# A change to a kernel

A Trainium2 kernel in raw Bass. Each change is traced through the code before it is run; then its result is given, and at the end why.

## The inputs

The reference program's inputs, by name, type and shape:

~~~text
x: float32 [4, 512, 512]
ctx_1024: float32 [4, 512, 256]
L0_attn_Wq: float32 [512, 512]
L0_attn_Wk: float32 [512, 512]
L0_attn_Wv: float32 [512, 512]
L0_attn_Wo: float32 [512, 512]
L0_attn_splat_positions: float32 [16, 8, 32]
L0_attn_splat_directions: float32 [16, 8, 32]
L0_attn_splat_log_scales: float32 [16, 8]
L0_attn_splat_log_amplitudes: float32 [16, 8]
L0_attn_directional_strength: float32 []
L0_attn_gsa_strength: float32 []
L0_xattn_in_proj_w: float32 [512, 256]
L0_xattn_conv_w: float32 [512, 4]
L0_xattn_conv_b: float32 [512]
L0_xattn_x_proj_w: float32 [48, 512]
L0_xattn_dt_proj_w: float32 [512, 16]
L0_xattn_dt_proj_b: float32 [512]
L0_xattn_A_log: float32 [512, 16]
L0_xattn_D: float32 [512]
L0_ffn_w_gate_up: float32 [4096, 512]
L0_ffn_w_proj: float32 [512, 2048]
~~~

## The kernel

This version passes the check below. Parts that the changes do not touch are left out, as marked.

~~~python
from contextlib import ExitStack
import concourse.bass as bass
from concourse import mybir
F32 = mybir.dt.float32
F32R = mybir.dt.float32r
BF16 = mybir.dt.bfloat16
F16 = mybir.dt.float16
ALU = mybir.AluOpType
ACT = mybir.ActivationFunctionType
AX_X = mybir.AxisListType.X
P = 128
B, S, H = 4, 512, 512
NH, D, NS = 16, 32, 8
DM, DI, DS, DR, DC = 256, 512, 16, 16, 4
HID = 4 * H
GS = 64
KT = H // P
KC = DM // P
NG = NH * D // P
HG = P // D
# ... lines 21 to 24 left out
LN_EPS = 1e-5
RMS_EPS = 2.0 ** -23
F_RING = 3
def decoder_layer(nc, x, ctx_in, Wq, Wk, Wv, Wo, pos, dirs, log_scales, log_amps, dir_strength,
                  gsa_strength, in_proj, conv_w, conv_b, x_proj, dt_proj, dt_bias, A_log, D_skip,
                  w_gu, w_proj, out):
    with ExitStack() as stack:
        def sb(name, shape, dt=F32):
            return stack.enter_context(nc.sbuf_tensor(name, shape, dt))
        def sem(name):
            return stack.enter_context(nc.semaphore(name))
        def dram(name, shape, dt=F32):
            return nc.dram_tensor(name, shape, dt, kind="Internal").ap()
        qk_parts = dram("qk_parts", (B, 2, 2, H, S))
# ... lines 39 to 42 left out
        ps = stack.enter_context(nc.psum_tensor("ps", [P, 8, 512], F32))
# ... lines 44 to 47 left out
        ident = sb("ident", [P, P])
        identb = sb("identb", [P, P], BF16)
        ones = sb("ones", [P, D])
# ... lines 51 to 53 left out
        head_mask = sb("head_mask", [P, NH, D])
        par = sb("par", [P, 16])
        convw = sb("convw", [P, KT, DC])
        chan = sb("chan", [P, 3, KT])
# ... lines 58 to 63 stand in the diff
        dA = sb("dA", [P, 2, 2, S])
# ... lines 65 to 69 left out
        X1 = sb("X1", [P, KT, H])
        XA = sb("XA", [P, KT, S])
        V = sb("V", [P, KT, H])
        XHL = V[:, :, :].bitcast(F16).rearrange("p k (z s) -> p z k s", z=2)
        QS = [sb(f"QS{i}", [P, HG, S], F32R) for i in range(2)]
# ... lines 75 to 80 stand in the diff
        SG = QAK[:, 0:2, :]
        HT = QAK[:, 2:4, :]
        SQ = QAK[:, 4, :]
        MX = sb("MX", [P, 2, KT, HG])
        BR = sb("BR", [HG, S], F32R)
        RD = sb("RD", [P, S])
# ... lines 87 to 89 left out
        BST = sb("BST", [P, KT, 6])
        MV = sb("MV", [P, KT, 2])
        VE = sb("VE", [P, KT])
        RS = sb("RS", [P, KT])
        KSUM = sb("KSUM", [P, 2])
        spare = sb("spare", [P, 1])
        s_par, s_const, s_consta, s_setup_pe = sem("s_par"), sem("s_const"), sem("s_consta"), sem("s_setup_pe")
        s_setup, s_setup_act, s_pool, s_W = sem("s_setup"), sem("s_setup_act"), sem("s_pool"), sem("s_W")
        s_bounce = sem("s_bounce")
        s_wt = [sem(f"s_wt{i}") for i in range(2)]
        s_wev_abs = sem("s_wev_abs")
        s_wb, s_qc, s_qr, s_wtr, s_wev = sem("s_wb"), sem("s_qc"), sem("s_qr"), sem("s_wtr"), sem("s_wev")
        s_wst = [sem(f"s_wst{i}") for i in range(2)]
        s_x, s_fill, s_ev, s_q32, s_hi, s_lo = (sem(n) for n in ("s_x", "s_fill", "s_ev", "s_q32", "s_hi", "s_lo"))
# ... lines 104 to 111 stand in the diff
        s_op, s_r1, s_st, s_mv, s_ve, s_rs, s_lnx = (sem(n) for n in (
            "s_op", "s_r1", "s_st", "s_mv", "s_ve", "s_rs", "s_lnx"))
        s_z, s_gate, s_yt, s_r2, s_x2t, s_xh, s_xl = (sem(n) for n in (
            "s_z", "s_gate", "s_yt", "s_r2", "s_x2t", "s_xh", "s_xl"))
        s_gu = [sem(f"s_gu{i}") for i in range(2)]
        s_wp = [sem(f"s_wp{i}") for i in range(2)]
        s_gp, s_up, s_sg, s_h, s_hh, s_hl, s_sq, s_acc, s_dn = (sem(n) for n in (
            "s_gp", "s_up", "s_sg", "s_h", "s_hh", "s_hl", "s_sq", "s_acc", "s_dn"))
        s_rms, s_ms, s_inv, s_r3, s_out = (sem(n) for n in ("s_rms", "s_ms", "s_inv", "s_r3", "s_out"))
# ... lines 121 to 153 left out
        def since(engine, semaphore, count):
            if type(count) is not int or count > 0:
                engine.wait_ge(semaphore, count)
# ... lines 157 to 163 left out
        def tile_halves(t):
            return early[t - EARLY_FROM:t - EARLY_FROM + 1] if t >= EARLY_FROM else []
        def fill_halves(r):
            return [late[PROJ_PLACES.index(r)]] if r in PROJ_PLACES else []
        def slot_halves(j):
# ... lines 169 to 175 stand in the diff
            def load_small():
# ... lines 177 to 201 left out
            def load_bc(bb, n):
# ... lines 203 to 205 left out
                rows = bc_rows[bb].rearrange("(z n) s -> z n s", z=2)[:, n, :]
                sp.dma_start(BC[:, n % 2, :, :], rows.partition_broadcast(P)).then_inc(s_bc[n % 2], 16)
            def store_bc(bb):
                sp.wait_ge(s_xdc, bb + 1)
                sp.dma_start(bc_rows[bb], XD[DR:DR + 2 * DS, :]).then_inc(s_bcw, 16)
# ... lines 211 to 221 stand in the diff
                        sp.dma_start(dst[D * r:D * r + D, :, :].bitcast(F32), src).then_inc(s_stack[i], 16)
# ... lines 223 to 226 left out
            def attention_phase(b):
                for r in range(2 * KT):
                    load_next_bc(b, fill_halves(r))
# ... lines 230 to 243 stand in the diff
            def ffn_phase(b, last):
# ... lines 245 to 305 left out
        def _(pool):
            def dBu(bb, n, a):
                g = half(bb, n, a)
                pool.wait_ge(s_du, bb + 1)
                pool.wait_ge(s_bc[n % 2], 16 * (DS // 2) * bb + 16 * (n // 2 + 1))
                if type(bb) is not int or bb > 0 or n > 0:
                    pool.wait_ge(s_yacc, g - 1)
# ... lines 313 to 320 stand in the diff
                pool.wait_ge(s_yacc, g)
                ya = YA[:, 2 * a:2 * a + 2, :]
                nc.gpsimd.tensor_tensor(ya, ya, ST[:, a, :, :], ALU.add).then_inc(s_yacc, 1)
            def attention_phase(b):
                places = [h for r in range(4 * KT) for h in fill_halves(r)]
                places += [h for j in range(NG) for chunk in slot_halves(j) for h in chunk]
                assert places == late
                for i, (n, a) in enumerate(late):
                    dBu(b, n, a)
                    if i > 0:
                        add_y(b, *late[i - 1])
                add_y(b, *late[-1])
                rstd(b, 0)
# ... lines 334 to 339 stand in the diff
                    dst = RD[:, :] if t == 0 else SQ
                    nc.gpsimd.tensor_tensor(dst, HT[:, t % 2, :], HT[:, t % 2, :], ALU.mult).then_inc(s_sq, 1)
                    pool.wait_ge(s_sq, NT * b + t + 1)
                    if t == 0:
# ... lines 344 to 352 stand in the diff
            made = [0]
            def link(ins):
                made[0] += 1
                ins.then_inc(s_pool, 1)
                pool.wait_ge(s_pool, made[0])
# ... lines 358 to 369 left out
            link(nc.gpsimd.affine_select(out=head_mask[:, :, :], in_=head_mask[:, :, :], compare_op=ALU.is_ge, fill=0.0,
                                         base=0, pattern=[[-NS, NH], [0, D]], channel_multiplier=1))
            nc.gpsimd.affine_select(out=head_mask[:, :, :], in_=head_mask[:, :, :], compare_op=ALU.is_ge, fill=0.0,
                                    base=NS - 1, pattern=[[NS, NH], [0, D]], channel_multiplier=-1).then_inc(s_const, 1)
# ... lines 374 to 392 left out
        def _(act):
            def exp_dA(bb, n, a):
# ... lines 395 to 398 left out
                for e in range(2):
# ... lines 400 to 411 stand in the diff
                    nc.scalar.copy(XP[:, e, :], bank).then_inc(s_xp, 1)
                    nc.scalar.activation(U[:, e, :], bank, ACT.Identity, bias=chan[:, 0, e:e + 1],
                                         scale=convw[:, e, DC - 1:DC]).then_inc(s_xp, 1)
            def prep_u(bb, e):
                act.wait_ge(s_cv, 3 * KT * bb + 3 * (e + 1))
                nc.scalar.activation(U[:, e, :], U[:, e, :], ACT.Silu).then_inc(s_u, 1)
# ... lines 418 to 426 left out
            def prep_softplus(bb):
# ... lines 428 to 430 left out
                nc.scalar.activation(DL[:, :, :], DL[:, :, :], ACT.Ln, bias=1.0).then_inc(s_ln, 1)
            def prep_skip(bb):
                act.wait_ge(s_u, KT * bb + KT)
                for e in range(KT):
                    nc.scalar.activation(YA[:, e, :], U[:, e, :], ACT.Copy, scale=chan[:, 2, e:e + 1]).then_inc(s_ya, 1)
            def bias_row(b, j):
                act.wait_ge(s_tm, NG * b + j + 1)
                since(act, s_brd, 16 * NG * b + 16 * j)
# ... lines 439 to 453 stand in the diff
                    nc.scalar.copy(PT[:, 0, u % 2, :], bank)
# ... lines 455 to 499 stand in the diff
                        if t > 2:
                            act.wait_ge(s_dn, NT * b + t - 2)
                        nc.scalar.copy(HL[:, (t - 1) % 2, :], HT[:, (t - 1) % 2, :]).then_inc(s_hh, 1)
                    if t < NT:
# ... lines 504 to 506 left out
                        nc.scalar.activation(SG[:, t % 2, :], ps[:, (2 * t) % F_RING, :], ACT.Silu).then_inc(s_sg, 1)
# ... lines 508 to 527 left out
            nc.scalar.activation(par[:, 10:11], par[:, 10:11], ACT.Exp, scale=-1.0).then_inc(s_setup_act, 1)
            act.wait_ge(s_setup, SETUP_MAX)
            nc.scalar.activation(lamp[0:NH, :], lamp[0:NH, :], ACT.Exp, bias=gsc[0:NH, 0:1]).then_inc(s_setup_act, 1)
            act.wait_ge(s_setup, SETUP_NORM)
            nc.scalar.activation(gsc[:, 4:6], gsc[:, 2:4], ACT.Sqrt).then_inc(s_setup_act, 1)
            act.wait_ge(s_setup_pe, 3)
            nc.scalar.copy(inT[:, 0, :], ps[:, 0, :])
            nc.scalar.copy(inT[:, 1, :], ps[:, 1, :])
# ... lines 536 to 541 stand in the diff
            prep_xd(0)
# ... lines 543 to 576 left out
        def _(dve):
            def scan_half(bb, n, a):
                g = half(bb, n, a)
                st = ST[:, a, :, :]
                flat = st.rearrange("p e s -> p (e s)")
                dve.wait_ge(s_dA, g + 1)
                dve.wait_ge(s_dBu, g + 1)
                nc.vector.tensor_tensor_scan(flat, dA[:, a, :, :].rearrange("p e s -> p (e s)"), flat, 0.0,
                                             ALU.mult, ALU.add).then_inc(s_scan, 1)
                dve.wait_ge(s_scan, g + 1)
                nc.vector.tensor_tensor(st, st, BC[:, n % 2, 1:2, :].broadcast_to((P, 2, S)), ALU.mult).then_inc(s_prod, 1)
# ... lines 588 to 595 left out
            def conv(bb, e):
                for k in range(DC - 2, -1, -1):
# ... lines 598 to 601 left out
                    nc.vector.scalar_tensor_tensor(out=U[:, e, s:S], in0=XP[:, e, 0:S - s], scalar=convw[:, e, k:k + 1],
                                                   in1=U[:, e, s:S], op0=ALU.mult, op1=ALU.add).then_inc(s_cv, 1)
            def relu_dt(bb, e):
                dve.wait_ge(s_abs, KT * bb + e + 1)
                nc.vector.tensor_scalar(DU[:, e, :], ps[:, F_RING, :], chan[:, 1, e:e + 1], 0.0, ALU.add, ALU.max).then_inc(s_rel, 1)
            def softplus_end(bb):
                dve.wait_ge(s_ln, bb + 1)
                dve.wait_ge(s_rel, KT * bb + KT)
                nc.vector.tensor_tensor(DL[:, :, :], DL[:, :, :], DU[:, :, :], ALU.add).then_inc(s_dl, 1)
# ... lines 611 to 630 stand in the diff
                    h, qt = i // KT, i % KT
# ... lines 632 to 665 stand in the diff
                                            ALU.min, ALU.mult).then_inc(s_gdir, 1)
                for z in range(2):
# ... lines 668 to 720 stand in the diff
                        nc.vector.tensor_tensor(HL[:, 2 + (t - 1) % 2, :], HT[:, (t - 1) % 2, :],
                                                HL[:, (t - 1) % 2, :].bitcast(F32), ALU.subtract).then_inc(s_hl, 1)
# ... lines 723 to 743 left out
                dve.wait_ge(s_rms, b + 1)
# ... lines 745 to 754 stand in the diff
                ins.then_inc(s_setup, 1)
                dve.wait_ge(s_setup, chain[0])
# ... lines 757 to 786 left out
            link(nc.vector.reciprocal(par[:, 9:11], par[:, 9:11]))
            link(nc.vector.tensor_copy(par[:, DIRS:DIRS + 1], par[:, 9:10]))
# ... lines 789 to 794 stand in the diff
            dve.wait_ge(s_const, 2)
            for h in range(HG):
# ... lines 797 to 838 left out
            attention_phase(B - 1)
            ffn_phase(B - 1, True)
# ... lines 841 to 852 stand in the diff
                        last = mm(ps[:, 4 + (2 + e) % 4, :], inT[:, k, e * P:(e + 1) * P], CT[:, k, :],
                                  start=(k == 0), stop=(k == KC - 1))
                    last.then_inc(s_ip, 1)
# ... lines 856 to 860 left out
            def prep_dt(bb, e):
# ... lines 862 to 865 left out
                mm(ps[:, F_RING, :], dtT[:, e * P:(e + 1) * P], XD[:, :], start=True, stop=True).then_inc(s_dt, 1)
            def max_scores(b, j, lo, hi):
# ... lines 868 to 873 stand in the diff
                    if n >= 2:
                        pe.wait_ge(s_mx, 16 * NG * b + n - 1)
                    if j > 0 and m == 0:
                        since(pe, s_br, NG * b + j)
                    mm(ps[:, n % 2, :], QS[i][0:3 * D, h, qt * P:(qt + 1) * P], KS[i][0:3 * D, h, :],
                       start=True, stop=True).then_inc(s_xs, 1)
            def transpose_max(b, j):
                pe.wait_ge(s_mx, 16 * NG * b + 16 * (j + 1))
                for qt in range(KT):
                    last = nc.tensor.transpose(ps[0:HG, 0, qt * P:(qt + 1) * P], MX[:, j % 2, qt, :], ident[:, :])
                last.then_inc(s_tm, 1)
            def values(b, j, kt):
# ... lines 886 to 894 stand in the diff
            def splat(b, u):
                j, z = u // 2, u % 2
                pe.wait_ge(s_q32, 2 * NG * b + u + 1)
                rows = slice(D * j, D * j + D)
# ... lines 899 to 901 left out
                mm(ps[rows, 2 + 2 * z, :], pos_bd[:, j, :], q32, start=False, stop=True, **tile)
                mm(ps[rows, 3 + 2 * z, :], dir_bd[:, j, :], q32, start=True, stop=True, **tile).then_inc(s_gsa, 1)
# ... lines 904 to 916 stand in the diff
                        last.then_inc(s_fill, 1)
                        continue
                    if r == KT:
                        pe.wait_ge(s_ev, 2 * KT * b + KT)
                    for k in range(KT):
                        if r < 2 * KT:
                            t = r - KT
                            last = mm(bank, XA[:, k, t * P:(t + 1) * P], W[:, 2, k, :], start=(k == 0), stop=(k == KT - 1))
                        else:
# ... lines 926 to 958 stand in the diff
                                pe.wait_ge(s_brd, 16 * NG * b + 16 * (j + 1))
                            for h in (2 * p, 2 * p + 1):
                                last = mm(ps[:, 2 + h, :], KS[i][0:3 * D + 1, h, kt * P:(kt + 1) * P],
# ... lines 962 to 973 stand in the diff
                        last = mm(ps[:, r, :], XA[:, j, r * P:(r + 1) * P], W[:, 3, j, :], start=(j == 0), stop=(j == NG - 1))
                    last.then_inc(s_op, 1)
            def down(b, t):
                pe.wait_ge(s_hl, NT * b + t + 1)
                pe.wait_ge(s_wp[t % 2], 16 * GU_USES * b + 16 * (t // 2 + 1))
                for r in range(KT):
                    for z in range(2):
                        last = mm(ps[:, 4 + r, :], HL[:, 2 * z + t % 2, r * P:(r + 1) * P], WP[:, t % 2, :],
                                  start=(t == 0 and z == 0), stop=(t == NT - 1 and z == 1))
# ... lines 983 to 988 stand in the diff
                for r in range(KT):
                    for e in range(KT):
                        last = nc.tensor.transpose(ps[:, r, e * P:(e + 1) * P], YA[:, e, r * P:(r + 1) * P], ident[:, :])
# ... lines 992 to 1001 stand in the diff
# ... lines 1002 to 1041 left out
            pe.wait_ge(s_setup, SETUP_SPLAT)
# ... lines 1043 to 1048 stand in the diff
                prep_dt(0, e)
# ... lines 1050 to 1070 left out
                ffn_phase(b, False)
# ... lines 1072 to 1078 stand in the diff
        'L0_xattn_conv_b', 'L0_xattn_x_proj_w', 'L0_xattn_dt_proj_w', 'L0_xattn_dt_proj_b', 'L0_xattn_A_log',
# ... lines 1080 to 1094 left out
~~~

## The check

Each version is built for the chip and then run in the instruction-level simulator with its race detector on. The run must end, and the outputs must be finite and agree with the reference within bounds. A version can fail by a data race, a semaphore race, a deadlock, NaN or inf, wrong values, a read of memory that it has not written, or a refusal by the build. The simulator fills memory that was never written with NaN and refuses most reads of bytes that still belong to an earlier tile.

## Change 1, to the kernel above

~~~diff
--- before.py
+++ after.py
@@ -58,6 +58,7 @@
         Aneg = sb("Aneg", [P, KT, DS])
         mhalf = sb("mhalf", [P, KT])
         POSSQ, NPD, NINV, AMP, DIRS, ONEMD, BL, ONEMB = range(8)
+        NONEMB = 11
         DL = sb("DL", [P, KT, S])
         DU = sb("DU", [P, KT, S])
         YA = sb("YA", [P, KT, S])
@@ -75,6 +76,7 @@
         KS = [sb(f"KS{i}", [P, HG, S], F32R) for i in range(2)]
         HL = QS[1]
         PT = sb("PT", [P, 2, HG, S])
+        QKP = PT[:, 1, :, :].bitcast(F32R)
         U = PT[:, 0, :, :]
         XP = PT[:, 1, :, :]
         QAK = sb("QAK", [P, 5, S])
@@ -104,8 +106,9 @@
         s_part = [sem(f"s_part{i}") for i in range(2)]
         s_gsa, s_dist, s_pj2, s_perp, s_gexp, s_gdir, s_aff = (sem(n) for n in (
             "s_gsa", "s_dist", "s_pj2", "s_perp", "s_gexp", "s_gdir", "s_aff"))
-        s_kat, s_ka, s_kv, s_kvm, s_nd, s_ndr, s_dg = (sem(n) for n in (
-            "s_kat", "s_ka", "s_kv", "s_kvm", "s_nd", "s_ndr", "s_dg"))
+        s_kat, s_ka, s_kv, s_kvm, s_den, s_rden, s_num = (sem(n) for n in (
+            "s_kat", "s_ka", "s_kv", "s_kvm", "s_den", "s_rden", "s_num"))
+        s_lnd, s_wrd = sem("s_lnd"), sem("s_wrd")
         s_stack = [sem(f"s_stack{i}") for i in range(2)]
         s_xs, s_mx, s_tm, s_br, s_brd = (sem(n) for n in ("s_xs", "s_mx", "s_tm", "s_br", "s_brd"))
         s_s, s_exp, s_pv, s_rd, s_nrm, s_at = (sem(n) for n in ("s_s", "s_exp", "s_pv", "s_rd", "s_nrm", "s_at"))
@@ -169,7 +172,9 @@
             todo = late[len(PROJ_PLACES):]
             mine = todo[len(todo) * j // NG:len(todo) * (j + 1) // NG]
             return [mine[len(mine) * c // KT:len(mine) * (c + 1) // KT] for c in range(KT)]
-        X_CHUNK = [0, 0, 5, 10, 16]
+        X_CHUNK = [[4, 8, 12, 16, 16]] + [[0, 4, 10, 16, 16]] * (NG - 2)
+        X_AHEAD = X_CHUNK[0][0]
+        FILL_BANKS = (0, 1, 2, 0, 1, 2, 0, 1, 6, 7, 0, 1, 6, 7, 6, 7)
         GU_USES = NT // 2
         @block.sync
         def _(sp):
@@ -211,11 +216,10 @@
             def load_stack(b, j):
                 i = j % 2
                 if j >= 2:
-                    sp.wait_ge(s_pv, KT * NG * b + KT * (j - 1))
+                    sp.wait_ge(s_s, 2 * KT * NG * b + 2 * KT * (j - 1))
                 else:
-                    parts = 32 * KT * b + 32 * (KT if j == 1 else 1)
-                    sp.wait_ge(s_part[0], parts)
-                    sp.wait_ge(s_part[1], parts)
+                    sp.wait_ge(s_part[0], 32 * KT * b + 32 * (j + 1))
+                    sp.wait_ge(s_part[1], 32 * KT * b + 32 * (j + 1))
                 for r, (zq, zk) in enumerate(((0, 0), (0, 1), (1, 0))):
                     for z, dst, part in ((0, QS[i], zq), (1, KS[i], zk)):
                         src = qk_parts[b, z, part, P * j:P * j + P, :].rearrange("(h p) s -> p h s", p=D)
@@ -230,14 +234,14 @@
                 for u in range(2 * NG):
                     j, z = u // 2, u % 2
                     sp.wait_ge(s_hi, 2 * NG * b + u + 1)
-                    sp.dma_start(qk_parts[b, z, 0, P * j:P * j + P, :], HL[:, u % 2, :].bitcast(F32)).then_inc(s_part[z], 16)
+                    sp.dma_start(qk_parts[b, z, 0, P * j:P * j + P, :], QKP[:, u % 2, :].bitcast(F32)).then_inc(s_part[z], 16)
                     sp.wait_ge(s_lo, 2 * NG * b + u + 1)
-                    sp.dma_start(qk_parts[b, z, 1, P * j:P * j + P, :], HL[:, 2 + u % 2, :].bitcast(F32)).then_inc(s_part[z], 16)
-                    if u == 1:
-                        load_stack(b, 0)
+                    sp.dma_start(qk_parts[b, z, 1, P * j:P * j + P, :], QKP[:, 2 + u % 2, :].bitcast(F32)).then_inc(s_part[z], 16)
+                    if u in (1, 3):
+                        load_stack(b, u // 2)
                     load_next_bc(b, fill_halves(2 * KT + u))
                 for j in range(NG):
-                    if j + 1 < NG:
+                    if 1 <= j < NG - 1:
                         load_stack(b, j + 1)
                     for chunk in slot_halves(j):
                         load_next_bc(b, chunk)
@@ -313,8 +317,9 @@
                 nc.gpsimd.tensor_tensor(ST[:, a, :, :], DU[:, 2 * a:2 * a + 2, :],
                                         BC[:, n % 2, 0:1, :].broadcast_to((P, 2, S)), ALU.mult).then_inc(s_dBu, 1)
             def rstd(b, k):
-                pool.wait_ge(s_ve, 3 * b + k + 1)
-                nc.gpsimd.tensor_tensor(RS[:, :], VE[:, :], mhalf[:, :], ALU.pow).then_inc(s_rs, 1)
+                for r in range(KT):
+                    pool.wait_ge(s_ve, 3 * KT * b + KT * k + r + 1)
+                    nc.gpsimd.tensor_tensor(RS[:, r:r + 1], VE[:, r:r + 1], mhalf[:, r:r + 1], ALU.pow).then_inc(s_rs, 1)
             def add_y(bb, n, a):
                 g = half(bb, n, a)
                 pool.wait_ge(s_prod, g + 1)
@@ -334,6 +339,9 @@
             def ffn_phase(b, last):
                 rstd(b, 1)
                 for t in range(NT):
+                    if not last:
+                        for n, a in tile_halves(t):
+                            dBu(b + 1, n, a)
                     pool.wait_ge(s_h, NT * b + t + 1)
                     if t > 0:
                         pool.wait_ge(s_acc, NT * b + t)
@@ -344,9 +352,6 @@
                         pool.sem_inc(s_acc, 1)
                     else:
                         nc.gpsimd.tensor_tensor(RD[:, :], RD[:, :], SQ, ALU.add).then_inc(s_acc, 1)
-                    if not last:
-                        for n, a in tile_halves(t):
-                            dBu(b + 1, n, a)
                 pool.wait_ge(s_ms, b + 1)
                 nc.gpsimd.tensor_tensor(RS[:, :], VE[:, :], mhalf[:, :], ALU.pow).then_inc(s_inv, 1)
                 rstd(b, 2)
@@ -400,12 +405,13 @@
                     last = nc.scalar.activation(dA[:, a, e, 1:S], DL[:, 2 * a + e, 1:S], ACT.Exp,
                                                 scale=Aneg[:, 2 * a + e, n:n + 1])
                 last.then_inc(s_dA, 1)
-            def prep_in(bb):
+            def prep_context(bb):
                 for k in range(KC):
                     act.wait_ge(s_ct, KC * bb + k + 1)
                     if type(bb) is not int or bb > 0:
                         since(act, s_r1, KT * bb)
                     nc.scalar.copy(CT[:, k, :], ps[:, 4 + k, :]).then_inc(s_ctc, 1)
+            def prep_in(bb):
                 for e in range(KT):
                     act.wait_ge(s_ip, KT * bb + e + 1)
                     bank = ps[:, 4 + (2 + e) % 4, :]
@@ -439,15 +445,26 @@
                 nc.scalar.mul(BR[:, :], ps[0:HG, 0, :], -1.0).then_inc(s_br, 1)
                 act.wait_ge(s_br, NG * b + j + 1)
                 act.dma_start(QS[j % 2][3 * D:3 * D + 1, :, :].bitcast(F32), BR[:, :].bitcast(F32)).then_inc(s_brd, 16)
+            def splat_exps(b):
+                for z in range(2):
+                    act.wait_ge(s_perp, 2 * b + z + 1)
+                    nc.scalar.activation(X1[:, 2 * z, :], X1[:, 2 * z, :], ACT.Exp, scale=par[:, NINV:NINV + 1])
+                    nc.scalar.activation(X1[:, 2 * z + 1, :], X1[:, 2 * z + 1, :], ACT.Exp,
+                                         scale=par[:, NINV:NINV + 1]).then_inc(s_gexp, 1)
+            def inverse_start(b, j):
+                act.wait_ge(s_pv, KT * NG * b + KT * (j + 1))
+                nc.scalar.activation(RD[:, :], ps[:, 7, :], ACT.Ln).then_inc(s_lnd, 1)
+                act.wait_ge(s_lnd, NG * b + j + 1)
+                nc.scalar.activation(RD[:, :], RD[:, :], ACT.Exp, scale=-1.0).then_inc(s_rd, 1)
             def attention_phase(b):
                 for r in range(2 * KT):
                     act.wait_ge(s_fill, 4 * KT * b + r + 1)
                     dst = XA[:, r, :] if r < KT else V[:, r - KT, :]
-                    nc.scalar.copy(dst, ps[:, (0, 1, 6, 7)[r % 4], :]).then_inc(s_ev, 1)
+                    nc.scalar.copy(dst, ps[:, FILL_BANKS[r], :]).then_inc(s_ev, 1)
                     for n, a in fill_halves(r):
                         exp_dA(b, n, a)
                 for u in range(2 * NG):
-                    bank = ps[:, (0, 1, 6, 7)[u % 4], :]
+                    bank = ps[:, FILL_BANKS[2 * KT + u], :]
                     act.wait_ge(s_fill, 4 * KT * b + 2 * KT + u + 1)
                     if u >= 2:
                         since(act, s_gsa, 2 * NG * b + u - 1)
@@ -455,45 +472,52 @@
                     nc.scalar.square(PT[:, 0, 2 + u % 2, :], bank).then_inc(s_q32, 1)
                     if u >= 2:
                         act.wait_ge(s_part[u % 2], 32 * KT * b + 32 * (u // 2))
-                    nc.scalar.copy(HL[:, u % 2, :], bank).then_inc(s_hi, 1)
+                    nc.scalar.copy(QKP[:, u % 2, :], bank).then_inc(s_hi, 1)
                     for n, a in fill_halves(2 * KT + u):
                         exp_dA(b, n, a)
+                bias_row(b, 0)
                 for z in range(2):
                     act.wait_ge(s_gsa, 2 * NG * (b + 1))
                     since(act, s_out, 16 * KT * b)
                     nc.scalar.activation(X1[:, 2 * z + 1, :], ps[:, 3 + 2 * z, :], ACT.Square,
                                          bias=par[:, NPD:NPD + 1]).then_inc(s_pj2, 1)
-                for z in range(2):
-                    act.wait_ge(s_perp, 2 * b + z + 1)
-                    nc.scalar.activation(X1[:, 2 * z, :], X1[:, 2 * z, :], ACT.Exp, scale=par[:, NINV:NINV + 1])
-                    nc.scalar.activation(X1[:, 2 * z + 1, :], X1[:, 2 * z + 1, :], ACT.Exp,
-                                         scale=par[:, NINV:NINV + 1]).then_inc(s_gexp, 1)
-                act.wait_ge(s_kat, b + 1)
-                nc.scalar.copy(QAK[:, 2, :], ps[:, 6, :]).then_inc(s_ka, 1)
-                bias_row(b, 0)
                 for j in range(NG):
                     halves = slot_halves(j)
+                    if j > 0:
+                        inverse_start(b, j - 1)
                     for kt in range(KT):
                         for p in range(2):
                             s = 2 * (KT * j + kt) + p
                             act.wait_ge(s_s, 2 * KT * NG * b + s + 1)
                             if KT * j + kt >= 2:
                                 act.wait_ge(s_pv, KT * NG * b + KT * j + kt - 1)
+                            elif kt == 1:
+                                act.wait_ge(s_part[0], 32 * KT * (b + 1))
+                                act.wait_ge(s_part[1], 32 * KT * (b + 1))
                             nc.scalar.activation(PT[:, kt % 2, 2 * p:2 * p + 2, :], ps[:, 2 + 2 * p:4 + 2 * p, :],
                                                  ACT.Exp, scale=SCALE).then_inc(s_exp, 1)
+                        if j == 0 and kt == 0:
+                            splat_exps(b)
+                        if j == NG - 1 and kt == 0:
+                            act.wait_ge(s_kat, b + 1)
+                            nc.scalar.copy(QAK[:, 2, :], ps[:, 1, :]).then_inc(s_ka, 1)
                         for n, a in halves[kt]:
                             exp_dA(b, n, a)
                     if j + 1 < NG:
                         bias_row(b, j + 1)
+                inverse_start(b, NG - 1)
             def ffn_phase(b, last):
+                for r in range(KT):
+                    if r == KT - 1 and not last:
+                        prep_context(b + 1)
+                    act.wait_ge(s_lnx, 3 * KT * b + r + 1)
+                    nc.scalar.activation(V[:, r, :], X1[:, r, :], ACT.Silu).then_inc(s_z, 1)
                 if not last:
                     prep_in(b + 1)
                 for r in range(KT):
-                    act.wait_ge(s_lnx, 3 * KT * b + r + 1)
-                    nc.scalar.activation(XA[:, r, :], X1[:, r, :], ACT.Silu).then_inc(s_z, 1)
-                for k in range(KT):
-                    act.wait_ge(s_x2t, KT * b + k + 1)
-                    nc.scalar.copy(XHL[:, 0, k, :], ps[:, 4 + k, :]).then_inc(s_xh, 1)
+                    act.wait_ge(s_x2t, KT * b + r + 1)
+                    nc.scalar.copy(XHL[:, 0, :, r * P:(r + 1) * P],
+                                   ps[:, 4 + r, :].rearrange("p (k c) -> p k c", k=KT)).then_inc(s_xh, 1)
                 for t in range(NT + 1):
                     if t > 0:
                         act.wait_ge(s_h, NT * b + t)
@@ -536,6 +560,7 @@
             act.wait_ge(s_const, 2)
             nc.scalar.copy(xpT[:, :, 0:DR + 2 * DS], ps[:, 2, :].rearrange("p (k c) -> p k c", k=KT)[:, :, 0:DR + 2 * DS])
             nc.scalar.copy(dtT[0:DR, :], ps[0:DR, 3, :]).then_inc(s_consta, 1)
+            prep_context(0)
             prep_in(0)
             for e in range(KT):
                 prep_u(0, e)
@@ -611,20 +636,23 @@
                 dve.wait_ge(s_dl, bb + 1)
                 dve.wait_ge(s_u, KT * bb + KT)
                 nc.vector.tensor_tensor(DU[:, :, :], DL[:, :, :], U, ALU.mult).then_inc(s_du, 1)
-            def layernorm(b, k):
-                for r in range(KT):
-                    dve.wait_ge((s_r1, s_r2, s_r3)[k], KT * b + r + 1)
-                    nc.vector.bn_stats(BST[:, r, :], X1[:, r, :]).then_inc(s_st, 1)
-                dve.wait_ge(s_st, 3 * KT * b + KT * k + KT)
-                nc.vector.memset(spare[:, :], 0.0)
-                for r in range(KT):
-                    nc.vector.bn_aggr(MV[:, r, :], BST[:, r, :]).then_inc(s_mv, 1)
-                dve.wait_ge(s_mv, 3 * KT * b + KT * k + KT)
-                nc.vector.tensor_scalar(VE[:, :], MV[:, :, 1], LN_EPS, None, ALU.add).then_inc(s_ve, 1)
-                dve.wait_ge(s_rs, 3 * b + k + 1)
-                for r in range(KT):
-                    nc.vector.tensor_scalar(X1[:, r, :], X1[:, r, :], MV[:, r, 0:1], RS[:, r:r + 1],
-                                            ALU.subtract, ALU.mult).then_inc(s_lnx, 1)
+            def layernorm(b, k, add):
+                base = 3 * KT * b + KT * k
+                for r in range(KT + 1):
+                    if r < KT:
+                        add(r)
+                        dve.wait_ge((s_r1, s_r2, s_r3)[k], KT * b + r + 1)
+                        nc.vector.bn_stats(BST[:, r, :], X1[:, r, :]).then_inc(s_st, 1)
+                        dve.wait_ge(s_st, base + r + 1)
+                        nc.vector.memset(spare[:, :], 0.0)
+                        nc.vector.bn_aggr(MV[:, r, :], BST[:, r, :]).then_inc(s_mv, 1)
+                        dve.wait_ge(s_mv, base + r + 1)
+                        nc.vector.tensor_scalar(VE[:, r:r + 1], MV[:, r, 1:2], LN_EPS, None, ALU.add).then_inc(s_ve, 1)
+                    if r > 0:
+                        q = r - 1
+                        dve.wait_ge(s_rs, base + r)
+                        nc.vector.tensor_scalar(X1[:, q, :], X1[:, q, :], MV[:, q, 0:1], RS[:, q:q + 1],
+                                                ALU.subtract, ALU.mult).then_inc(s_lnx, 1)
             def max_tiles(b, j, lo, hi):
                 for i in range(lo, hi):
                     n = 16 * j + i
@@ -632,34 +660,26 @@
                     dve.wait_ge(s_xs, 16 * NG * b + n + 1)
                     nc.vector.tensor_reduce(MX[:, j % 2, qt, h:h + 1], ps[:, n % 2, :], AX_X, ALU.max).then_inc(s_mx, 1)
             def normalise(b, j):
-                dve.wait_ge(s_pv, KT * NG * b + KT * (j + 1))
-                nc.vector.reciprocal(RD[:, :], ps[:, 7, :]).then_inc(s_rd, 1)
+                dr, vr = X1[:, 0, :], X1[:, 1, :]
                 dve.wait_ge(s_rd, NG * b + j + 1)
-                nc.vector.scalar_tensor_tensor(out=RD[:, :], in0=ps[:, 6, :], scalar=par[:, ONEMB:ONEMB + 1],
+                nc.vector.tensor_tensor(dr, ps[:, 7, :], RD[:, :], ALU.mult)
+                nc.vector.scalar_tensor_tensor(out=vr, in0=ps[:, 6, :], scalar=par[:, NONEMB:NONEMB + 1],
                                                in1=RD[:, :], op0=ALU.mult, op1=ALU.mult).then_inc(s_nrm, 1)
                 dve.wait_ge(s_nrm, NG * b + j + 1)
-                nc.vector.tensor_tensor(XA[:, j, :], XA[:, j, :], RD[:, :], ALU.add).then_inc(s_at, 1)
-            def attention_phase(b):
-                for r in range(2 * KT):
-                    for n, a in fill_halves(r):
-                        scan_half(b, n, a)
-                for u in range(2 * NG):
-                    dve.wait_ge(s_hi, 2 * NG * b + u + 1)
-                    if u >= 2:
-                        dve.wait_ge(s_part[u % 2], 32 * KT * b + 32 * (u // 2))
-                    nc.vector.tensor_tensor(HL[:, 2 + u % 2, :], ps[:, (0, 1, 6, 7)[u % 4], :], HL[:, u % 2, :].bitcast(F32),
-                                            ALU.subtract).then_inc(s_lo, 1)
-                    for n, a in fill_halves(2 * KT + u):
-                        scan_half(b, n, a)
+                nc.vector.scalar_tensor_tensor(out=XA[:, j, :], in0=dr, scalar=2.0, in1=vr,
+                                               op0=ALU.subtract, op1=ALU.mult).then_inc(s_wrd, 1)
+            def splat_distances(b):
                 for z in range(2):
                     dve.wait_ge(s_gsa, 2 * NG * (b + 1))
                     since(dve, s_out, 16 * KT * b)
                     nc.vector.tensor_scalar(X1[:, 2 * z, :], ps[:, 2 + 2 * z, :], par[:, POSSQ:POSSQ + 1], 0.0,
                                             ALU.add, ALU.max).then_inc(s_dist, 1)
+            def splat_perp(b):
                 for z in range(2):
                     dve.wait_ge(s_dist, 2 * b + z + 1)
                     dve.wait_ge(s_pj2, 2 * b + z + 1)
                     nc.vector.tensor_tensor(X1[:, 2 * z + 1, :], X1[:, 2 * z, :], X1[:, 2 * z + 1, :], ALU.subtract).then_inc(s_perp, 1)
+            def splat_affinities(b):
                 for z in range(2):
                     dve.wait_ge(s_gexp, 2 * b + z + 1)
                     nc.vector.tensor_scalar(X1[:, 2 * z + 1, :], X1[:, 2 * z + 1, :], 1.0, par[:, DIRS:DIRS + 1],
@@ -668,53 +688,92 @@
                     dve.wait_ge(s_gdir, 2 * b + z + 1)
                     nc.vector.scalar_tensor_tensor(out=QAK[:, z, :], in0=X1[:, 2 * z, :], scalar=par[:, ONEMD:ONEMD + 1],
                                                    in1=X1[:, 2 * z + 1, :], op0=ALU.mult, op1=ALU.add).then_inc(s_aff, 1)
-                max_tiles(b, 0, 0, 16)
+            def splat_weights(b):
                 dve.wait_ge(s_aff, 2 * b + 2)
                 nc.vector.reduce_sum(KSUM[:, 0:1], QAK[:, 1, :], AX_X).then_inc(s_kvm, 1)
                 dve.wait_ge(s_kvm, 4 * b + 1)
                 nc.vector.tensor_scalar(KSUM[:, 1:2], KSUM[:, 0:1], par[:, AMP:AMP + 1], None, ALU.mult).then_inc(s_kvm, 1)
                 dve.wait_ge(s_kvm, 4 * b + 2)
+                nc.vector.tensor_scalar(QAK[:, 4, 0:P].rearrange("p (h n) -> p h n", n=NS), head_mask[:, :, 0:NS],
+                                        KSUM[:, 1:2], None, ALU.mult).then_inc(s_kvm, 1)
+            def splat_normalise(b):
+                rden = X1[:, 2, :]
+                dve.wait_ge(s_den, b + 1)
+                nc.vector.tensor_scalar(rden, ps[:, 0, :], 1e-8, None, ALU.add).then_inc(s_rden, 1)
+                dve.wait_ge(s_rden, 3 * b + 1)
+                nc.vector.reciprocal(rden, rden).then_inc(s_rden, 1)
+                dve.wait_ge(s_rden, 3 * b + 2)
+                nc.vector.tensor_tensor(QAK[:, 0, :], QAK[:, 0, :], rden, ALU.mult).then_inc(s_rden, 1)
+            def splat_kv(b):
                 mask = head_mask[:, :, :].rearrange("p h d -> p (h d)")
-                nc.vector.tensor_scalar(QAK[:, 4, :], mask, KSUM[:, 1:2], None, ALU.mult).then_inc(s_kvm, 1)
                 dve.wait_ge(s_kv, b + 1)
-                nc.vector.scalar_tensor_tensor(out=QAK[:, 3, :], in0=ps[:, 7, :], scalar=par[:, AMP:AMP + 1], in1=mask,
+                nc.vector.scalar_tensor_tensor(out=QAK[:, 3, :], in0=ps[:, 1, :], scalar=par[:, AMP:AMP + 1], in1=mask,
                                                op0=ALU.mult, op1=ALU.mult).then_inc(s_kvm, 1)
-                for j in range(NG):
-                    n = NG * b + j
-                    dve.wait_ge(s_nd, n + 1)
-                    since(dve, s_dg, n)
-                    nc.vector.tensor_scalar(RD[:, :], ps[:, 3 + 2 * (j % 2), :], 1e-8, None, ALU.add).then_inc(s_ndr, 1)
-                    dve.wait_ge(s_ndr, 2 * n + 1)
-                    nc.vector.reciprocal(RD[:, :], RD[:, :]).then_inc(s_ndr, 1)
-                    dve.wait_ge(s_ndr, 2 * n + 2)
-                    nc.vector.scalar_tensor_tensor(out=XA[:, j, :], in0=ps[:, 2 + 2 * (j % 2), :], scalar=par[:, BL:BL + 1],
-                                                   in1=RD[:, :], op0=ALU.mult, op1=ALU.mult).then_inc(s_dg, 1)
+            def add_splat(b, j):
+                dve.wait_ge(s_wrd, NG * b + j + 1)
+                dve.wait_ge(s_num, NG * b + j + 1)
+                nc.vector.scalar_tensor_tensor(out=XA[:, j, :], in0=ps[:, j % 2, :], scalar=par[:, BL:BL + 1],
+                                               in1=XA[:, j, :], op0=ALU.mult, op1=ALU.add).then_inc(s_at, 1)
+            def attention_phase(b):
+                for r in range(2 * KT):
+                    for n, a in fill_halves(r):
+                        scan_half(b, n, a)
+                for u in range(2 * NG):
+                    if u >= NG:
+                        max_tiles(b, 0, 4 * (u - NG), 4 * (u - NG) + 2)
+                    dve.wait_ge(s_hi, 2 * NG * b + u + 1)
+                    if u >= 2:
+                        dve.wait_ge(s_part[u % 2], 32 * KT * b + 32 * (u // 2))
+                    nc.vector.tensor_tensor(QKP[:, 2 + u % 2, :], ps[:, FILL_BANKS[2 * KT + u], :],
+                                            QKP[:, u % 2, :].bitcast(F32), ALU.subtract).then_inc(s_lo, 1)
+                    if u >= NG:
+                        max_tiles(b, 0, 4 * (u - NG) + 2, 4 * (u - NG) + 4)
+                    for n, a in fill_halves(2 * KT + u):
+                        scan_half(b, n, a)
+                splat_distances(b)
+                max_tiles(b, 1, 0, X_AHEAD)
+                splat_perp(b)
                 for j in range(NG):
                     halves = slot_halves(j)
                     for c in range(KT):
                         if j + 1 < NG:
-                            max_tiles(b, j + 1, X_CHUNK[c], X_CHUNK[c + 1])
+                            max_tiles(b, j + 1, X_CHUNK[j][c], X_CHUNK[j][c + 1])
+                        if j > 0 and c == 0:
+                            normalise(b, j - 1)
+                        if j == 0 and c == 1:
+                            splat_affinities(b)
+                            splat_weights(b)
+                        if j == NG - 1:
+                            if c == 0:
+                                splat_normalise(b)
+                            if c == 1:
+                                splat_kv(b)
+                            if c == 2:
+                                add_splat(b, 0)
+                                add_splat(b, 1)
                         for n, a in halves[c]:
                             scan_half(b, n, a)
-                        if j > 0 and c == 0:
-                            normalise(b, j - 1)
+                add_splat(b, 2)
                 normalise(b, NG - 1)
-                for r in range(KT):
+                add_splat(b, 3)
+                def add(r):
                     dve.wait_ge(s_op, KT * b + r + 1)
                     nc.vector.tensor_tensor(X1[:, r, :], ps[:, r, :], XIN[:, r, :], ALU.add).then_inc(s_r1, 1)
-                layernorm(b, 0)
+                layernorm(b, 0, add)
             def ffn_phase(b, last):
                 for e in range(KT):
                     dve.wait_ge(s_z, KT * b + e + 1)
                     dve.wait_ge(s_yacc, 2 * DS * (b + 1))
-                    nc.vector.tensor_tensor(YA[:, e, :], YA[:, e, :], XA[:, e, :], ALU.mult).then_inc(s_gate, 1)
-                for r in range(KT):
+                    nc.vector.tensor_tensor(YA[:, e, :], YA[:, e, :], V[:, e, :], ALU.mult).then_inc(s_gate, 1)
+                def add_y_rows(r):
                     dve.wait_ge(s_yt, KT * b + r + 1)
                     nc.vector.tensor_tensor(X1[:, r, :], ps[:, r, :], X1[:, r, :], ALU.add).then_inc(s_r2, 1)
-                layernorm(b, 1)
-                for k in range(KT):
-                    dve.wait_ge(s_xh, KT * b + k + 1)
-                    nc.vector.tensor_tensor(XHL[:, 1, k, :], ps[:, 4 + k, :], XHL[:, 0, k, :], ALU.subtract).then_inc(s_xl, 1)
+                layernorm(b, 1, add_y_rows)
+                for r in range(KT):
+                    rows = slice(r * P, (r + 1) * P)
+                    dve.wait_ge(s_xh, KT * b + r + 1)
+                    nc.vector.tensor_tensor(XHL[:, 1, :, rows], ps[:, 4 + r, :].rearrange("p (k c) -> p k c", k=KT),
+                                            XHL[:, 0, :, rows], ALU.subtract).then_inc(s_xl, 1)
                 for t in range(NT + 1):
                     if t > 0:
                         dve.wait_ge(s_hh, NT * b + t)
@@ -745,10 +804,10 @@
                 nc.vector.tensor_scalar(VE[:, :], ps[:, 3, 0:KT], 1.0 / HID, RMS_EPS, ALU.mult, ALU.add).then_inc(s_ms, 1)
                 dve.wait_ge(s_inv, b + 1)
                 dve.wait_ge(s_dn, NT * (b + 1))
-                for r in range(KT):
+                def add_ffn(r):
                     nc.vector.scalar_tensor_tensor(out=X1[:, r, :], in0=ps[:, 4 + r, :], scalar=RS[:, r:r + 1],
                                                    in1=X1[:, r, :], op0=ALU.mult, op1=ALU.add).then_inc(s_r3, 1)
-                layernorm(b, 2)
+                layernorm(b, 2, add_ffn)
             chain = [0]
             def link(ins):
                 chain[0] += 1
@@ -789,6 +848,7 @@
             link(nc.vector.tensor_scalar(par[:, ONEMD:ONEMD + 1], par[:, 9:10], -1.0, 1.0, ALU.mult, ALU.add))
             link(nc.vector.tensor_scalar(par[:, BL:BL + 1], par[:, 10:11], 0.1, 0.05, ALU.mult, ALU.min))
             link(nc.vector.tensor_scalar(par[:, ONEMB:ONEMB + 1], par[:, BL:BL + 1], -1.0, 1.0, ALU.mult, ALU.add))
+            link(nc.vector.tensor_scalar(par[:, NONEMB:NONEMB + 1], par[:, ONEMB:ONEMB + 1], -1.0, None, ALU.mult))
             link(nc.vector.tensor_scalar(Aneg[:, :, :], Aneg[:, :, :], -1.0, None, ALU.mult))
             assert chain[0] == SETUP_SPLAT
             dve.wait_ge(s_setup_pe, 5)
@@ -841,12 +901,13 @@
         @block.tensor
         def _(pe):
             mm = nc.tensor.matmul
-            def prep_in(bb):
+            def prep_context(bb):
                 pe.wait_ge(s_cn, 16 * bb + 16)
                 for k in range(KC):
                     for r in range(KT):
                         last = nc.tensor.transpose(ps[:, 4 + k, r * P:(r + 1) * P], CN[:, r, k * P:(k + 1) * P], ident[:, :])
                     last.then_inc(s_ct, 1)
+            def prep_in(bb):
                 pe.wait_ge(s_ctc, KC * bb + KC)
                 for e in range(KT):
                     for k in range(KC):
@@ -868,6 +929,8 @@
                 i = j % 2
                 if lo == 0 and hi > 0:
                     pe.wait_ge(s_stack[i], 96 * (2 * b + j // 2 + 1))
+                if lo == 0 and j == 0:
+                    pe.wait_ge(s_lo, 2 * NG * b + 4)
                 for m in range(lo, hi):
                     n = 16 * j + m
                     h, qt = m // KT, m % KT
@@ -886,9 +949,9 @@
                 pe.wait_ge(s_exp, 2 * KT * NG * b + 2 * (KT * j + kt) + 2)
                 if kt == 0:
                     since(pe, s_nrm, NG * b + j)
-                for bank, lhs in ((6, None), (7, ones)):
+                for bank in (6, 7):
                     for h in range(HG):
-                        w = V[:, kt, (HG * j + h) * D:(HG * j + h + 1) * D] if lhs is None else ones[:, :]
+                        w = V[:, kt, (HG * j + h) * D:(HG * j + h + 1) * D] if bank == 6 else ones[:, :]
                         last = mm(ps[D * h:D * h + D, bank, :], w, PT[:, kt % 2, h, :], start=(kt == 0), stop=(kt == KT - 1),
                                   tile_position=(0, D * h))
                 last.then_inc(s_pv, 1)
@@ -904,13 +967,14 @@
             def attention_phase(b):
                 pe.wait_ge(s_x, 16 * b + 16)
                 for r in range(4 * KT):
-                    bank = ps[:, (0, 1, 6, 7)[r % 4], :]
-                    if r == 2:
+                    bank = ps[:, FILL_BANKS[r], :]
+                    before = [q for q in range(r) if FILL_BANKS[q] == FILL_BANKS[r]]
+                    if r == 2 * KT:
                         since(pe, s_r3, KT * b)
-                    if 4 <= r < 12:
-                        pe.wait_ge(s_ev, 2 * KT * b + r - 3)
-                    if r >= 12:
-                        pe.wait_ge(s_lo, 2 * NG * b + r - 11)
+                    if before and before[-1] < 2 * KT:
+                        pe.wait_ge(s_ev, 2 * KT * b + before[-1] + 1)
+                    elif before:
+                        pe.wait_ge(s_lo, 2 * NG * b + before[-1] - 2 * KT + 1)
                     if r < KT:
                         for k in range(KT):
                             last = nc.tensor.transpose(bank[:, k * P:(k + 1) * P], XIN[:, k, r * P:(r + 1) * P], ident[:, :])
@@ -926,33 +990,24 @@
                             j, z = (r - 2 * KT) // 2, r % 2
                             last = mm(bank, W[:, z, k, j * P:(j + 1) * P], XA[:, k, :], start=(k == 0), stop=(k == KT - 1))
                     last.then_inc(s_fill, 1)
+                    first = 4 * (r - 3 * KT)
+                    if r >= 3 * KT:
+                        max_scores(b, 0, first, first + 2)
                     if r >= 2 * KT + 1:
                         splat(b, r - 2 * KT - 1)
+                    if r >= 3 * KT:
+                        max_scores(b, 0, first + 2, first + 4)
+                transpose_max(b, 0)
                 splat(b, 2 * NG - 1)
-                pe.wait_ge(s_lo, 2 * NG * (b + 1))
-                max_scores(b, 0, 0, 16)
-                pe.wait_ge(s_aff, 2 * b + 2)
-                for k in range(KT):
-                    last = nc.tensor.transpose(ps[:, 6, k * P:(k + 1) * P], QAK[:, 1, k * P:(k + 1) * P], ident[:, :])
-                last.then_inc(s_kat, 1)
-                transpose_max(b, 0)
-                pe.wait_ge(s_ka, b + 1)
-                for k in range(KT):
-                    last = mm(ps[:, 7, :], QAK[:, 2, k * P:(k + 1) * P], V[:, k, :], start=(k == 0), stop=(k == KT - 1))
-                last.then_inc(s_kv, 1)
-                pe.wait_ge(s_kvm, 4 * b + 4)
-                for j in range(NG):
-                    if j >= 2:
-                        pe.wait_ge(s_dg, NG * b + j - 1)
-                    mm(ps[:, 2 + 2 * (j % 2), :], QAK[:, 3, j * P:(j + 1) * P], QAK[:, 0, :], start=True, stop=True)
-                    mm(ps[:, 3 + 2 * (j % 2), :], QAK[:, 4, j * P:(j + 1) * P], QAK[:, 0, :], start=True, stop=True).then_inc(s_nd, 1)
+                max_scores(b, 1, 0, X_AHEAD)
                 for j in range(NG):
                     i = j % 2
                     for kt in range(KT):
                         for p in range(2):
                             s = 2 * (KT * j + kt) + p
                             if s < 2:
-                                pe.wait_ge(s_dg, NG * b + NG - 1 + p)
+                                pe.wait_ge(s_dist, 2 * (b + 1))
+                                pe.wait_ge(s_pj2, 2 * (b + 1))
                             else:
                                 pe.wait_ge(s_exp, 2 * KT * NG * b + s - 1)
                             if kt == 0:
@@ -962,12 +1017,31 @@
                                           QS[i][0:3 * D + 1, h, :], start=True, stop=True)
                             last.then_inc(s_s, 1)
                         if j + 1 < NG:
-                            max_scores(b, j + 1, X_CHUNK[kt], X_CHUNK[kt + 1])
+                            max_scores(b, j + 1, X_CHUNK[j][kt], X_CHUNK[j][kt + 1])
+                        elif kt == 0:
+                            pe.wait_ge(s_br, NG * (b + 1))
+                            pe.wait_ge(s_kvm, 4 * b + 3)
+                            mm(ps[:, 0, :], QAK[:, 4, 0:P], QAK[:, 0, :], start=True, stop=True).then_inc(s_den, 1)
+                            for k in range(KT):
+                                last = nc.tensor.transpose(ps[:, 1, k * P:(k + 1) * P], QAK[:, 1, k * P:(k + 1) * P], ident[:, :])
+                            last.then_inc(s_kat, 1)
+                        elif kt == 1:
+                            pe.wait_ge(s_ka, b + 1)
+                            for k in range(KT):
+                                last = mm(ps[:, 1, :], QAK[:, 2, k * P:(k + 1) * P], V[:, k, :], start=(k == 0), stop=(k == KT - 1))
+                            last.then_inc(s_kv, 1)
                         if kt > 0:
                             values(b, j, kt - 1)
+                        if j == NG - 1 and kt >= 2:
+                            pe.wait_ge(s_kvm, 4 * b + 4)
+                            pe.wait_ge(s_rden, 3 * b + 3)
+                            for g in (2 * kt - 4, 2 * kt - 3):
+                                if g >= 2:
+                                    pe.wait_ge(s_at, NG * b + g - 1)
+                                mm(ps[:, g % 2, :], QAK[:, 3, g * P:(g + 1) * P], QAK[:, 0, :], start=True, stop=True).then_inc(s_num, 1)
+                        if j + 1 < NG and kt == KT - 1:
+                            transpose_max(b, j + 1)
                     values(b, j, KT - 1)
-                    if j + 1 < NG:
-                        transpose_max(b, j + 1)
                 pe.wait_ge(s_at, NG * (b + 1))
                 for r in range(KT):
                     for j in range(NG):
@@ -983,6 +1057,7 @@
                 last.then_inc(s_dn, 1)
             def ffn_phase(b, last_batch):
                 if not last_batch:
+                    prep_context(b + 1)
                     prep_in(b + 1)
                 pe.wait_ge(s_r1, KT * (b + 1))
                 pe.wait_ge(s_gate, KT * (b + 1))
@@ -992,10 +1067,10 @@
                     last.then_inc(s_yt, 1)
                 if not last_batch:
                     pe.wait_ge(s_xp, 2 * KT * (b + 2))
-                pe.wait_ge(s_lnx, 3 * KT * b + 2 * KT)
-                for k in range(KT):
-                    for r in range(KT):
-                        last = nc.tensor.transpose(ps[:, 4 + k, r * P:(r + 1) * P], X1[:, r, k * P:(k + 1) * P], ident[:, :])
+                for r in range(KT):
+                    pe.wait_ge(s_lnx, 3 * KT * b + KT + r + 1)
+                    for k in range(KT):
+                        last = nc.tensor.transpose(ps[:, 4 + r, k * P:(k + 1) * P], X1[:, r, k * P:(k + 1) * P], ident[:, :])
                     last.then_inc(s_x2t, 1)
                 pe.wait_ge(s_xl, KT * (b + 1))
                 for t in range(NT + 1):
@@ -1043,6 +1118,7 @@
             nc.tensor.transpose(ps[0:D, 4, 0:P], sp_pos, ident[:, :]).then_inc(s_setup_pe, 1)
             nc.tensor.transpose(ps[0:D, 5, 0:P], sp_dir, ident[:, :]).then_inc(s_setup_pe, 1)
             pe.wait_ge(s_consta, 2)
+            prep_context(0)
             prep_in(0)
             prep_xd(0)
             for e in range(KT):
@@ -1072,7 +1148,7 @@
             attention_phase(B - 1)
             ffn_phase(B - 1, True)
 N_PAR = 14
-SETUP_MAX, SETUP_AMP, SETUP_NORM, SETUP_SPLAT = 2, 5, 9, 29
+SETUP_MAX, SETUP_AMP, SETUP_NORM, SETUP_SPLAT = 2, 5, 9, 30
 _INS = ['x', 'ctx_1024', 'L0_attn_Wq', 'L0_attn_Wk', 'L0_attn_Wv', 'L0_attn_Wo', 'L0_attn_splat_positions',
         'L0_attn_splat_directions', 'L0_attn_splat_log_scales', 'L0_attn_splat_log_amplitudes',
         'L0_attn_directional_strength', 'L0_attn_gsa_strength', 'L0_xattn_in_proj_w', 'L0_xattn_conv_w',
~~~

### Trace

1. The diff in its order.
 - `NONEMB = 11` takes a column of `par` (16 wide). `QKP` is an F32R view of `PT[:, 1]`. `s_nd, s_ndr, s_dg` give way to `s_den, s_rden, s_num, s_lnd, s_wrd`.
 - `X_CHUNK` becomes per slot, with `X_AHEAD` 4. `FILL_BANKS` has 16 entries over banks 0, 1, 2, 6, 7.
 - SP: stack 1 loads at u=3, stacks 2 and 3 behind `s_s`; part stores come from `QKP`.
 - Pool: `rstd` goes by column; `dBu` moves ahead of the `s_h` wait.
 - ACT: `prep_context` is split off, Ln/Exp inverse added, splat exps moved into slot 0, `QAK[:, 2]` copied in slot 3, silu goes to `V`, `XHL` is written by row block.
 - DVE: pipelined layernorm, Newton step in `normalise`, splat pieces spread over slots, gate reads `V`.
 - PE: interleaved max scores, den/kv/num in slot 3, transposes by row. `SETUP_SPLAT` becomes 30.

2. Setup. One `link` is added before `assert chain[0] == SETUP_SPLAT`, so 29+1=30. The added link reads `ONEMB`, whose own link waited. Column 11 is written last, before any read as `NONEMB`. `X_CHUNK` has 1+2=3 lists for j=0..2.

3. Fill banks. r=10 uses bank 0 after q=6, so it waits `s_ev` 7. r=12 (bank 6) follows q=8: `s_lo` 1. r=14 follows q=12: `s_lo` 5, which is u=4. Are r=0..7 safe before `s_r3`? They touch banks 0–2, the FFN ring; the last `down` waits `s_hl`, which follows `s_h`, the last ring read. Banks 6 and 7 start at r=8, after `since(pe, s_r3, KT * b)`. The evictions into `V` overwrite `XHL`, whose matmuls precede `s_fill` on the in-order PE. Closed.

4. Max scores inside the fills. Banks 0 and 1 last held r=10 and r=11, u=2 and 3; `pe.wait_ge(s_lo, 2 * NG * b + 4)` covers them. At r=12 DVE runs max tiles 0–1, then lo of u=4, then tiles 2–3; PE issues fill 12, scores 0–1, splat 3, scores 2–3. PE needs stack 0, which SP loads after u=1. No cycle. The removed wait for all `s_lo` mattered to banks 6 and 7: `transpose_max(b, 0)` waits `s_mx` 16, and tiles 14–15 follow lo of u=7 in DVE's strict FIFO.

5. `QKP` and the stacks. u=2 waits `s_part[0]` 32 before reusing its slot. The stack waits are 32 for j=0 and 64 for j=1, exact at u=1 and u=3. `QS[1]` is also `HL`: fills from r=8 follow `s_r3`, which follows `s_dn`, so the old reads are over.

6. Does `load_stack(b, 2)` read parts of u=4,5 before they land? The skill says two DMAs on a queue are not ordered. It waits `s_s` for 8 scores. Score 4 waits `s_exp` 3; exp 2 (kt=1) comes after ACT's `act.wait_ge(s_part[0], 32 * KT * (b + 1))` and its twin. So 8 scores imply all parts. The same wait guards `PT[:, 1]` against the store DMAs.

7. `PT[:, 0]` at slot 0, kt=0: splat reads it, and ACT waited all `s_gsa` before pj2. Banks 2–5: the first scores wait `s_dist` and `s_pj2` at 2(b+1). `bias_row(b, 0)` now precedes pj2 and needs only `s_tm`, which needs no distance work.

8. Slots. In slot 1: ACT `inverse_start(0)` waits `s_pv` 4; RD gets Ln, then Exp behind `s_lnd`; DVE waits `s_rd`. `values(1, 0)` waits `s_nrm` 1 before rewriting banks 6 and 7. RD is rewritten only after the next `s_pv`, hence after that `s_nrm`. `dr` has no increment, but the same-engine wait is on `s_nrm`, raised by the later instruction. Algebra: (dr−2)·(−(1−b)·v·r) = (1−b)·v·r·(2−dr), a Newton reciprocal. `X1[:, 0:2]` is free after the affinities of slot 0, c=1. Each DVE instruction has at most one PSUM tensor.

9. Slot-order deadlock. PE at kt=3 waits 16 max tiles, issued by kt=2. DVE's c=1 scans need from ACT only its work after kt=1, whose scores precede that wait. DVE's `normalise` at c=0 needs the previous slot's values. ACT's kt=2 needs `values(j, 0)`, done at kt=1. No ring found.

10. Slot 3. kt=0: PE waits `s_br` 4 (bank 0 free) and `s_kvm` 3, writes den to bank 0 and transposes to bank 1, whose max reads ended. ACT copies, `s_ka`; kt=1 writes kv to bank 1; `splat_kv` raises `s_kvm` 4. kt=2: num 0 and 1 wait `s_kvm` 4 and `s_rden` 3, so both banks have been read. g=2 and 3 wait `s_at` 1 and 2, raised at c=2. The last `add_splat(3)` waits `s_wrd` 4. The den matrix has 16·8=128 columns; row m gives the den of head m//8, so scaling `QAK[:, 0]` by splat row before the masked kv is the same quotient.

11. Layernorm. Does column-wise `rstd(b, 2)` clobber `RS` still used by `add_ffn`? Pool writes column r only after `s_ve` for r, which DVE raises after `add_ffn(r)`; later adds read later columns. Counts: DVE waits base+r for column r−1. `VE` was read before `s_inv`, which DVE awaits.

12. FFN. `V` takes silu after `s_lnx`, after all values; PE waits all `s_gate` before anything leads to `XHL`. Bank 4+r: xh, then xl, then `s_xl`. `prep_context` in ACT at r=3 waits `s_r1` 4(b+1); that add needs no `s_z`. Banks 4,5 were last read by exps that values awaited; 6,7 by `s_at`.

13. Pool `dBu` before `s_h`: might it hold up squares that DVE needs? It waits `s_du`, `s_bc` and `s_yacc` g−1. DVE's and SP's exact places in the FFN loop are left out; nothing printed closes a cycle.

14. Weighing. No fault follows from the printed lines. The riskiest new access is the load of stacks 2 and 3 without a part wait, closed by ACT's `s_part` waits at kt=1 through `s_exp` and `s_s`. The unprinted part of the pool move leaves some doubt. The forecast is a pass.

Verdict before the run: it passes the check (chance of passing: 80 in 100).

### Result

The version passed the check.

## Why change 1 passed

A near version failed with a data race:

~~~text
RaceCondition: Single-core race (core 0)
WRITE(XA) without proper synchronization with prior op READ(XA) which is PE instruction #616, but this WRITE is only synchronized with PE instructions through #615.
Prior Instruction I-7271 :  PE Matmult out=[dt.float32@ps_set+1024:[[4096, 128], [1, 512]]] in=[dt.float32@W_set+6144:[[8192, 128], [1, 512]], dt.float32@XA_set+256:[[2048, 128], [1, 128]]] start_tensor_calc=True stop_tensor_calc=False tile_size=(128, 128) tile_position=(0, 0) 
[cut]
~~~

From that version to this one:

~~~diff
--- before.py
+++ after.py
@@ -512,5 +512,5 @@
                         prep_context(b + 1)
                     act.wait_ge(s_lnx, 3 * KT * b + r + 1)
-                    nc.scalar.activation(XA[:, r, :], X1[:, r, :], ACT.Silu).then_inc(s_z, 1)
+                    nc.scalar.activation(V[:, r, :], X1[:, r, :], ACT.Silu).then_inc(s_z, 1)
                 if not last:
                     prep_in(b + 1)
@@ -765,5 +765,5 @@
                     dve.wait_ge(s_z, KT * b + e + 1)
                     dve.wait_ge(s_yacc, 2 * DS * (b + 1))
-                    nc.vector.tensor_tensor(YA[:, e, :], YA[:, e, :], XA[:, e, :], ALU.mult).then_inc(s_gate, 1)
+                    nc.vector.tensor_tensor(YA[:, e, :], YA[:, e, :], V[:, e, :], ALU.mult).then_inc(s_gate, 1)
                 def add_y_rows(r):
                     dve.wait_ge(s_yt, KT * b + r + 1)
~~~

The easiest place to break is where the SiLU result goes. The new `layernorm(b, k, add)` normalises row block `q = r - 1` right after the statistics of block `r`, so `s_lnx` for block 0 needs only `s_op` 2.

PE may then still be issuing the output projection for r=2 and 3, each reading a column range of every `XA[:, j, :]`. The near version wrote `XA[:, r, :]` at that point. Its message names PE #616, reading `XA_set+256` with `W_set+6144` into `ps_set+1024`: r=2, j=0, bank 2. The write was ordered only through #615, likely the last matmul of r=1, which raises `s_op` 2. The printed part of the message does not name the writer, but of the differing lines only the SiLU one writes `XA`, and moving it to `V` ended the race.

The rule, from the code and the message: a count covers only reads issued up to its increment. The old layernorm waited for all four `s_r1` before any `s_lnx`, which protected `XA` there.

`V` is safe because its last readers, the kv and `values` matmuls, precede the projection through `s_pv`, `s_rd`, `s_wrd`, `s_at` and `pe.wait_ge(s_at, NG * (b + 1))`. The later `XHL` overwrite of `V` follows the gate's reads through `pe.wait_ge(s_gate, KT * (b + 1))` and `s_x2t`.

On a chip. No chip run of this version is shown, and a pass in the simulator leaves that open.

The trace in hindsight. The forecast was right. Step 12 decided it, with "`V` takes silu after `s_lnx`, after all values" and the `s_gate` wait before `XHL`. It did not ask what the earlier `s_lnx` would have done to `XA`, and step 14 put the greatest risk on the stack loads instead. Step 3, on `s_h` as the last ring read, and step 13, on the moved `dBu`, rested on left-out lines. The pass settles both doubts for the simulated run only.

To carry over. When a layernorm is pipelined by row block, check each buffer written behind its per-block semaphore against matmuls of later blocks that still read it, since the first count no longer implies that the whole projection has finished.
